# A change to a kernel

A Trainium2 kernel in raw Bass. Each change is traced through the code before it is run; then its result is given, and at the end why.

## The inputs

From the reference program:

~~~python
kernel_name = 'mk_cond_resid_d1_seqx_r8_565f58'
_drawn_inputs = setup_inputs
def setup_inputs(seed: int=0):
    np.random.seed(seed)
    _w = jnp.asarray
    def _rec_inputs():
        import jax
        import jax.numpy as jnp
        _rk = jax.random.key(seed)
        x = -0.0003929 + 0.9999 * jax.random.normal(jax.random.fold_in(_rk, 1), (32, 128, 128), jnp.float32)
        _lenS = 128 - jax.random.randint(jax.random.fold_in(_rk, 7), (32,), 0, max(1, 128 // 4) + 1, jnp.int32)
        _lenS2 = 128 - jax.random.randint(jax.random.fold_in(_rk, 8), (32,), 0, max(1, 128 // 4) + 1, jnp.int32)
        itok_B_0_7 = jax.random.randint(jax.random.fold_in(_rk, 11), (32,), 0, 8, jnp.int32)
        return (x, itok_B_0_7)
    x, itok_B_0_7 = _rec_inputs()
    def _L0_cond_setup():
        import jax, jax.numpy as jnp
        import numpy as np
        B, S, D, F = (32, 64, 128, 512)
        R_COMMON, R_DOMAIN, E = (16, 16, 8)
        ALPHA = 2.0
        def _expert_lora(x, expert_ids, Wa, Wb):
            Ab = Wa[expert_ids]
            Bb = Wb[expert_ids]
            low = jnp.einsum('bsd,brd->bsr', x, Ab)
            return ALPHA * jnp.einsum('bsr,bor->bso', low, Bb)
        key = jax.random.key(seed)
        ks = jax.random.split(key, 12)
        sd = lambda k, shape: jax.random.normal(k, shape, dtype=jnp.float32) * (1.0 / np.sqrt(shape[-1]))
        return {'hidden_states': jax.random.normal(ks[0], (B, S, D), dtype=jnp.float32), 'expert_ids': jax.random.randint(ks[1], (B,), 0, E, dtype=jnp.int32), 'wi': sd(ks[2], (F, D)), 'wo': sd(ks[3], (D, F)), 'common_wi_a': sd(ks[4], (R_COMMON, D)), 'common_wi_b': sd(ks[5], (F, R_COMMON)), 'common_wo_a': sd(ks[6], (R_COMMON, F)), 'common_wo_b': sd(ks[7], (D, R_COMMON)), 'experts_wi_a': sd(ks[8], (E, R_DOMAIN, D)), 'experts_wi_b': sd(ks[9], (F, R_DOMAIN)) * jnp.ones((E, 1, 1)) * 0.0 + sd(ks[9], (E, F, R_DOMAIN)), 'experts_wo_a': sd(ks[10], (E, R_DOMAIN, F)), 'experts_wo_b': sd(ks[11], (E, D, R_DOMAIN))}
    _L0_cond_all = _L0_cond_setup()
    _L0_cond_in = {k: v for k, v in _L0_cond_all.items() if k in ('wi', 'wo', 'common_wi_a', 'common_wi_b', 'common_wo_a', 'common_wo_b', 'experts_wi_a', 'experts_wi_b', 'experts_wo_a', 'experts_wo_b')}
    del _L0_cond_all
    return {'x': x, 'itok_B_0_7': itok_B_0_7, 'L0_cond_wi': _L0_cond_in['wi'], 'L0_cond_wo': _L0_cond_in['wo'], 'L0_cond_common_wi_a': _L0_cond_in['common_wi_a'], 'L0_cond_common_wi_b': _L0_cond_in['common_wi_b'], 'L0_cond_common_wo_a': _L0_cond_in['common_wo_a'], 'L0_cond_common_wo_b': _L0_cond_in['common_wo_b'], 'L0_cond_experts_wi_a': _L0_cond_in['experts_wi_a'], 'L0_cond_experts_wi_b': _L0_cond_in['experts_wi_b'], 'L0_cond_experts_wo_a': _L0_cond_in['experts_wo_a'], 'L0_cond_experts_wo_b': _L0_cond_in['experts_wo_b']}
def setup_inputs(seed=0):
    import zlib
    import numpy as np
    out = dict(_drawn_inputs(seed))
    spreads = {}
    factors = {}
    for name, (base, spread) in spreads.items():
        noise = np.random.default_rng([zlib.crc32(name.encode()), seed]).standard_normal(out[name].shape)
        drawn = base * np.exp(spread * noise) if base else spread * noise
        out[name] = jnp.asarray(drawn.astype(out[name].dtype))
    for name, factor in factors.items():
        out[name] = (out[name] * factor).astype(out[name].dtype)
    return out
~~~

## The kernel

This version passes the check below.

~~~python
import concourse.bass as bass
import concourse.mybir as mybir
B, S, D, F, R, E = 32, 128, 128, 512, 16, 8
ALPHA = 2.0
ROWS = 4
GROUPS = B // ROWS
PAIRS = ROWS // 2
TOK = ROWS * S
CH = F // 128
BLK = 4 * R
P_WI, P_EA, P_MASK, P_END = 0, F, F + E * R, F + E * R + 2
C_IA, C_IB, C_OA, C_OB, C_END = 0, D, D + F, D + 2 * F, 2 * D + 2 * F
def build(nc, x_t, x, ids, packed, common, ei_b, eo_a, eo_b, wo_t, out):
    F32, F32R, I32 = mybir.dt.float32, mybir.dt.float32r, mybir.dt.int32
    ALU, ACT = mybir.AluOpType, mybir.ActivationFunctionType
    from contextlib import ExitStack
    ctx = ExitStack()
    with ctx:
        def sb(name, shape, dt):
            return ctx.enter_context(nc.sbuf_tensor(name, shape, dt))
        def bank(name):
            return ctx.enter_context(nc.psum_tensor(name, [128, 512], F32))
        def sem(name):
            return ctx.enter_context(nc.semaphore(name))
        ids_sb = sb("ids_sb", [1, B], I32)
        xt_sb = sb("xt_sb", [128, GROUPS, TOK], F32)
        x_sb = sb("x_sb", [128, 2, GROUPS // 2, ROWS, D], F32)
        packed_sb = sb("packed_sb", [128, P_END], F32)
        common_sb = sb("common_sb", [R, C_END], F32)
        eo_a_sb = sb("eo_a_sb", [R, E, F], F32)
        eo_b_sb = sb("eo_b_sb", [R, E, D], F32)
        wo_sb = sb("wo_sb", [128, CH, D], F32)
        ei_b_raw = sb("ei_b_raw", [128, PAIRS, F], F32)
        w1 = sb("w1", [128, F], F32)
        w1_hi = sb("w1_hi", [128, F], F32R)
        w1_lo = sb("w1_lo", [128, F], F32R)
        wo_common = sb("wo_common", [128, CH, D], F32)
        w2 = sb("w2", [128, E, CH, D], F32)
        ea_blocks = sb("ea_blocks", [128, E, 2, BLK], F32R)
        pair_a = sb("pair_a", [128, PAIRS, 2, 2 * BLK], F32R)
        ei_b_hi = sb("ei_b_hi", [128, PAIRS, F], F32R)
        pair_b = sb("pair_b", [128, 2, PAIRS, F], F32R)
        x_hi = sb("x_hi", [128, 2, TOK], F32R)
        x_lo = sb("x_lo", [128, 2, TOK], F32R)
        low_hi = sb("low_hi", [128, TOK], F32R)
        low_blocks = sb("low_blocks", [128, 2, PAIRS, 2, S], F32R)
        hidden = sb("hidden", [128, 2, CH, TOK], F32)
        out_sb = sb("out_sb", [128, 2, ROWS, D], F32)
        up_ps = [bank(f"up_ps{c}") for c in range(CH)]
        low_ps = bank("low_ps")
        down_ps = [bank(f"down_ps{p}") for p in range(2)]
        fold_ps = bank("fold_ps")
        w2_ps = [down_ps[1], fold_ps, down_ps[0]]
        ids_in, common_in, packed_in = sem("ids_in"), sem("common_in"), sem("packed_in")
        x0_in, x1_in, xt_in = sem("x0_in"), sem("x1_in"), sem("xt_in")
        eo_in, wo_in = sem("eo_in"), sem("wo_in")
        ei_b_in = [sem(f"ei_b_in{q}") for q in range(PAIRS)]
        w1_product, wo_product, w2_product = sem("w1_product"), sem("wo_product"), sem("w2_product")
        low_product = sem("low_product")
        up_product = sem("up_product")
        down_product = sem("down_product")
        w1_hi_made, ea_hi_made = sem("w1_hi_made"), sem("ea_hi_made")
        x_hi_made = sem("x_hi_made")
        ei_b_hi_made = sem("ei_b_hi_made")
        low_hi_made = sem("low_hi_made")
        hidden_made = sem("hidden_made")
        w1_made, w1_lo_made, ea_made = sem("w1_made"), sem("w1_lo_made"), sem("ea_made")
        wo_common_made, w2_made = sem("wo_common_made"), sem("w2_made")
        x_lo_made = sem("x_lo_made")
        pair_a_made = sem("pair_a_made")
        pair_b_made = sem("pair_b_made")
        low_made = sem("low_made")
        out_made = sem("out_made")
        zeroed = sem("zeroed")
        out_slot = [sem(f"out_slot{p}") for p in range(2)]
        ea = packed_sb[:, P_EA:P_MASK].rearrange("p (e r) -> p e r", e=E)
        ea_blk = ea_blocks[:, :, :, :].rearrange("p e w (b r) -> p e (w b) r", r=R)
        neg_low_mask = packed_sb[:, P_MASK:P_MASK + 1]
        neg_b_mask = packed_sb[:, P_MASK + 1:P_MASK + 2]
        block = ctx.enter_context(nc.Block())
        @block.sync
        def _(sp):
            sp.dma_start(ids_sb[:, :], ids).then_inc(ids_in, 16)
            sp.dma_start(common_sb[:, :], common).then_inc(common_in, 16)
            sp.dma_start(packed_sb[:, :], packed).then_inc(packed_in, 16)
            def gather_ei_b(g, first=False):
                for r in range(ROWS):
                    q = r // 2
                    e = sp.value_load(ids_sb[0:1, bass.ds(g * ROWS + r, 1)], min_val=0, max_val=E - 1)
                    if not first and r % 2 == 0:
                        sp.wait_ge(pair_b_made, g * PAIRS - PAIRS + q + 1)
                    src = bass.AP(ei_b.tensor, e * (R * F), [[0, 4], [F, R], [1, F]])
                    at = BLK * (r % 2)
                    sp.dma_start(ei_b_raw[at:at + BLK, q, :], src).then_inc(ei_b_in[q], 16)
            def store(g, p):
                sp.wait_ge(out_made, g + 1)
                sp.dma_start(out[:, bass.ds(g, 1), :, :].rearrange("t g r d -> t (g r) d"),
                             out_sb[:, p, :, :]).then_inc(out_slot[p], 16)
            sp.wait_ge(ids_in, 16)
            gather_ei_b(0, first=True)
            gather_ei_b(1)
            with sp.Fori(0, (GROUPS - 2) // 2) as i:
                for k in range(2):
                    g = i * 2 + (k + 1)
                    gather_ei_b(g + 1)
                    store(g - 1, k)
            store(GROUPS - 2, 0)
            store(GROUPS - 1, 1)
            for p in range(2):
                sp.wait_ge(out_slot[p], 16 + 16 * (GROUPS // 2))
        @block.gpsimd
        def _(pool):
            pool.memset(ea_blk[:, :, 4:7, :].bitcast(F32), 0.0).then_inc(zeroed, 1)
            pool.memset(low_blocks[:, :, :, :, :].bitcast(F32), 0.0).then_inc(zeroed, 1)
            pool.dma_start(xt_sb[:, 2:GROUPS, :], x_t[:, 2:GROUPS, :]).then_inc(xt_in, 16)
        @block.scalar
        def _(act):
            act.dma_start(xt_sb[:, 0, :], x_t[:, 0, :]).then_inc(x0_in, 16)
            act.dma_start(eo_a_sb[:, :, :], eo_a).then_inc(eo_in, 16)
            act.dma_start(eo_b_sb[:, :, :], eo_b).then_inc(eo_in, 16)
            act.dma_start(wo_sb[:, :, :], wo_t).then_inc(wo_in, 16)
            act.dma_start(xt_sb[:, 1, :], x_t[:, 1, :]).then_inc(x1_in, 16)
            for p in range(2):
                act.dma_start(x_sb[:, p, :, :, :], x[:, p, :, :, :]).then_inc(out_slot[p], 16)
            def split_x(g, p, loaded):
                if loaded is xt_in:
                    act.wait_ge(up_product, g * CH - CH)
                act.wait_ge(loaded, 16)
                act.activation(x_hi[:, p, :], xt_sb[:, bass.ds(g, 1), :].rearrange("p g t -> p (g t)"),
                               ACT.Copy).then_inc(x_hi_made, 1)
            def split_ei_b(g, first=False):
                for q in range(PAIRS):
                    if not first:
                        act.wait_ge(pair_b_made, g * PAIRS - PAIRS + q + 1)
                    act.wait_ge(ei_b_in[q], g * 32 + 32)
                    act.activation(ei_b_hi[:, q, :], ei_b_raw[:, q, :], ACT.Copy).then_inc(ei_b_hi_made, 1)
            def split_low(g, first=False):
                if not first:
                    act.wait_ge(low_made, g * 2)
                act.wait_ge(low_product, g + 1)
                act.activation(low_hi[:, :], low_ps[:, :], ACT.Copy).then_inc(low_hi_made, 1)
            def relu(g, p, c):
                act.wait_ge(up_product, g * CH + c + 1)
                act.activation(hidden[:, p, c, :], up_ps[c][:, :], ACT.Relu).then_inc(hidden_made, 1)
            def group(g, p, loaded=None, prepare=True):
                if prepare:
                    split_x(g + 1, 1 - p, loaded)
                relu(g, p, 0)
                relu(g, p, 1)
                if prepare:
                    split_ei_b(g + 1)
                    split_low(g + 1)
                relu(g, p, 2)
                relu(g, p, 3)
            split_x(0, 0, x0_in)
            act.wait_ge(packed_in, 16)
            act.activation(ea_blk[:, :, 0:3, :],
                           ea.rearrange("p e (o r) -> p e o r", o=1).to_broadcast([128, E, 3, R]),
                           ACT.Copy, scale=ALPHA).then_inc(ea_hi_made, 1)
            act.activation(ea_blk[:, :, 7, :], ea, ACT.Copy, scale=ALPHA).then_inc(ea_hi_made, 1)
            act.wait_ge(w1_made, 1)
            act.activation(w1_hi[:, :], w1[:, :], ACT.Copy).then_inc(w1_hi_made, 1)
            split_low(0, first=True)
            split_ei_b(0, first=True)
            group(0, 0, x1_in)
            with act.Fori(0, (GROUPS - 2) // 2) as i:
                group(i * 2 + 1, 1, xt_in)
                group(i * 2 + 2, 0, xt_in)
            group(GROUPS - 1, 1, prepare=False)
        @block.vector
        def _(dve):
            def low_part_x(g, p):
                dve.wait_ge(x_hi_made, g + 1)
                dve.tensor_tensor(x_lo[:, p, :], xt_sb[:, bass.ds(g, 1), :].rearrange("p g t -> p (g t)"),
                                  x_hi[:, p, :], ALU.subtract).then_inc(x_lo_made, 1)
            def gather_ea(g, first=False):
                for r in range(ROWS):
                    e = dve.value_load(ids_sb[0:1, bass.ds(g * ROWS + r, 1)], min_val=0, max_val=E - 1)
                    if not first and r == 0:
                        dve.wait_ge(low_product, g)
                    dve.tensor_scalar(pair_a[:, r // 2, :, BLK * (r % 2):BLK * (r % 2) + BLK],
                                      ea_blocks[:, bass.ds(e, 1), :, :].rearrange("p e w c -> p (e w) c"),
                                      1.0, None, ALU.mult).then_inc(pair_a_made, 1)
            def blocks_b(g, p):
                for q in range(PAIRS):
                    dve.wait_ge(ei_b_hi_made, g * PAIRS + q + 1)
                    dve.scalar_tensor_tensor(out=pair_b[:, p, q, :], in0=ei_b_hi[:, q, :], scalar=neg_b_mask,
                                             in1=ei_b_raw[:, q, :], op0=ALU.mult, op1=ALU.add)\
                        .then_inc(pair_b_made, 1)
            def blocks_low(g, p):
                dve.wait_ge(low_hi_made, g + 1)
                for h in range(2):
                    at = slice(BLK * h, BLK * h + BLK)
                    dve.scalar_tensor_tensor(
                        out=low_blocks[at, p, :, h, :],
                        in0=low_hi[at, :].rearrange("p (q h t) -> p q h t", q=PAIRS, h=2)[:, :, h, :],
                        scalar=packed_sb[at, P_MASK:P_MASK + 1],
                        in1=low_ps[at, :].rearrange("p (q h t) -> p q h t", q=PAIRS, h=2)[:, :, h, :],
                        op0=ALU.mult, op1=ALU.add).then_inc(low_made, 1)
            def finish(i, p):
                g = i * 2 + p
                dve.wait_ge(out_slot[p], i * 16 + 16)
                dve.wait_ge(down_product, g + 1)
                dve.tensor_tensor(out_sb[:, p, :, :].rearrange("p r d -> p (r d)"), down_ps[p][:, :],
                                  x_sb[:, p, bass.ds(i, 1), :, :].rearrange("p i r d -> p (i r d)"), ALU.add)\
                    .then_inc(out_made, 1)
            def add_w2(e):
                dve.wait_ge(w2_product, e + 1)
                dve.scalar_tensor_tensor(out=w2[:, e, :, :].rearrange("p c d -> p (c d)"),
                                         in0=w2_ps[e % 3][:, :], scalar=ALPHA,
                                         in1=wo_common[:, :, :].rearrange("p c d -> p (c d)"),
                                         op0=ALU.mult, op1=ALU.add).then_inc(w2_made, 1)
            def group(g, p, i):
                low_part_x(g + 1, 1 - p)
                gather_ea(g + 1)
                blocks_b(g + 1, 1 - p)
                blocks_low(g + 1, 1 - p)
                finish(i, 1 - p)
            dve.wait_ge(packed_in, 16)
            dve.wait_ge(w1_product, 1)
            dve.scalar_tensor_tensor(out=w1[:, :], in0=fold_ps[:, :], scalar=ALPHA, in1=packed_sb[:, P_WI:P_EA],
                                     op0=ALU.mult, op1=ALU.add).then_inc(w1_made, 1)
            dve.wait_ge(ea_hi_made, 1)
            dve.scalar_tensor_tensor(out=ea_blk[:, :, 3, :], in0=ea, scalar=ALPHA, in1=ea_blk[:, :, 0, :],
                                     op0=ALU.mult, op1=ALU.subtract).then_inc(ea_made, 1)
            dve.wait_ge(ea_hi_made, 2)
            dve.wait_ge(zeroed, 1)
            dve.wait_ge(ea_made, 1)
            dve.wait_ge(ids_in, 16)
            gather_ea(0, first=True)
            low_part_x(0, 0)
            dve.wait_ge(w1_hi_made, 1)
            dve.tensor_tensor(w1_lo[:, :], w1[:, :], w1_hi[:, :], ALU.subtract).then_inc(w1_lo_made, 1)
            dve.wait_ge(zeroed, 2)
            blocks_low(0, 0)
            blocks_b(0, 0)
            dve.wait_ge(wo_in, 16)
            dve.wait_ge(wo_product, 1)
            dve.scalar_tensor_tensor(out=wo_common[:, :, :].rearrange("p c d -> p (c d)"), in0=down_ps[0][:, :],
                                     scalar=ALPHA, in1=wo_sb[:, :, :].rearrange("p c d -> p (c d)"),
                                     op0=ALU.mult, op1=ALU.add).then_inc(wo_common_made, 1)
            dve.wait_ge(wo_common_made, 1)
            add_w2(0)
            add_w2(1)
            add_w2(2)
            low_part_x(1, 1)
            gather_ea(1)
            add_w2(3)
            add_w2(4)
            blocks_b(1, 1)
            blocks_low(1, 1)
            for e in range(5, E):
                add_w2(e)
            with dve.Fori(0, (GROUPS - 2) // 2) as i:
                group(i * 2 + 1, 1, i)
                group(i * 2 + 2, 0, i)
            finish(GROUPS // 2 - 1, 0)
            finish(GROUPS // 2 - 1, 1)
        @block.tensor
        def _(pe):
            def fold_w2(e):
                if e == 1:
                    pe.wait_ge(w1_made, 1)
                elif e == 2:
                    pe.wait_ge(wo_common_made, 1)
                elif e >= 3:
                    pe.wait_ge(w2_made, e - 2)
                for c in range(CH):
                    last = pe.matmul(w2_ps[e % 3][:, c * D:(c + 1) * D], eo_a_sb[:, e, c * 128:(c + 1) * 128],
                                     eo_b_sb[:, e, :], start=True, stop=True)
                last.then_inc(w2_product, 1)
            def low(g, p, first=False):
                if not first:
                    pe.wait_ge(low_made, g * 2)
                pe.wait_ge(pair_a_made, (g + 1) * ROWS)
                pe.wait_ge(x_lo_made, g + 1)
                for q in range(PAIRS):
                    cols = slice(q * 2 * S, (q + 1) * 2 * S)
                    pe.matmul(low_ps[:, cols], pair_a[:, q, 0, :], x_hi[:, p, cols], start=True, stop=False)
                    last = pe.matmul(low_ps[:, cols], pair_a[:, q, 1, :], x_lo[:, p, cols], start=False, stop=True)
                last.then_inc(low_product, 1)
            def up(g, p, c, first=False):
                if not first:
                    pe.wait_ge(hidden_made, g * CH - CH + c + 1)
                cw = slice(c * 128, (c + 1) * 128)
                pe.matmul(up_ps[c][:, :], w1_hi[:, cw], x_hi[:, p, :], start=True, stop=False)
                pe.matmul(up_ps[c][:, :], w1_hi[:, cw], x_lo[:, p, :], start=False, stop=False)
                pe.matmul(up_ps[c][:, :], w1_lo[:, cw], x_hi[:, p, :], start=False, stop=False)
                if c == 0:
                    pe.wait_ge(low_made, g * 2 + 2)
                    pe.wait_ge(pair_b_made, (g + 1) * PAIRS)
                for q in range(PAIRS):
                    last = pe.matmul(up_ps[c][:, q * 2 * S:(q + 1) * 2 * S], pair_b[:, p, q, cw],
                                     low_blocks[:, p, q, :, :].rearrange("p h t -> p (h t)"),
                                     start=False, stop=(q == PAIRS - 1))
                last.then_inc(up_product, 1)
            def down(g, p, r):
                e = pe.value_load(ids_sb[0:1, bass.ds(g * ROWS + r, 1)], min_val=0, max_val=E - 1)
                if r == 0:
                    pe.wait_ge(hidden_made, (g + 1) * CH)
                for c in range(CH):
                    last = pe.matmul(down_ps[p][:, r * D:(r + 1) * D], hidden[:, p, c, r * S:(r + 1) * S],
                                     w2[:, bass.ds(e, 1), c, :].rearrange("p e d -> p (e d)"),
                                     start=(c == 0), stop=(c == CH - 1))
                if r == ROWS - 1:
                    last.then_inc(down_product, 1)
            def group(g, p, prepare=True):
                for j in range(ROWS):
                    up(g, p, j)
                    down(g - 1, 1 - p, j)
                    if j == 1 and prepare:
                        low(g + 1, 1 - p)
            pe.wait_ge(common_in, 16)
            pe.matmul(fold_ps[:, :], common_sb[:, C_IA:C_IB], common_sb[:, C_IB:C_OA], start=True, stop=True)\
                .then_inc(w1_product, 1)
            for c in range(CH):
                last = pe.matmul(down_ps[0][:, c * D:(c + 1) * D], common_sb[:, C_OA + c * 128:C_OA + (c + 1) * 128],
                                 common_sb[:, C_OB:C_END], start=True, stop=True)
            last.then_inc(wo_product, 1)
            low(0, 0, first=True)
            pe.wait_ge(eo_in, 32)
            fold_w2(0)
            pe.wait_ge(w1_lo_made, 1)
            pe.wait_ge(ids_in, 16)
            up(0, 0, 0, first=True)
            fold_w2(1)
            fold_w2(2)
            up(0, 0, 1, first=True)
            fold_w2(3)
            fold_w2(4)
            low(1, 1)
            up(0, 0, 2, first=True)
            fold_w2(5)
            fold_w2(6)
            up(0, 0, 3, first=True)
            fold_w2(7)
            pe.wait_ge(w2_made, E)
            with pe.Fori(0, (GROUPS - 2) // 2) as i:
                group(i * 2 + 1, 1)
                group(i * 2 + 2, 0)
            group(GROUPS - 1, 1, prepare=False)
            pe.wait_ge(out_made, GROUPS - 2)
            for r in range(ROWS):
                down(GROUPS - 1, 1, r)
def kernel(x, itok_B_0_7, L0_cond_wi, L0_cond_wo, L0_cond_common_wi_a, L0_cond_common_wi_b,
           L0_cond_common_wo_a, L0_cond_common_wo_b, L0_cond_experts_wi_a, L0_cond_experts_wi_b,
           L0_cond_experts_wo_a, L0_cond_experts_wo_b):
    import numpy as np
    import concourse.bacc as bacc
    from concourse.bass_utils import run_bass_kernel_spmd
    def lay(a):
        return np.ascontiguousarray(a)
    x = np.asarray(x)
    row = np.arange(128) % BLK // R
    masks = np.stack([np.where(row == 1, -1.0, 0.0), np.where(row == 2, -1.0, 0.0)], 1).astype(np.float32)
    ei_a = np.asarray(L0_cond_experts_wi_a).reshape(E * R, D)
    eo_a, eo_b = np.asarray(L0_cond_experts_wo_a), np.asarray(L0_cond_experts_wo_b)
    arrays = {
        "x_t": lay(x.reshape(B * S, D).T).reshape(D, GROUPS, TOK),
        "x": lay(x.reshape(GROUPS // 2, 2, ROWS, S, D).transpose(3, 1, 0, 2, 4)),
        "ids": lay(np.asarray(itok_B_0_7).reshape(1, B)),
        "packed": lay(np.concatenate([np.asarray(L0_cond_wi).T, ei_a.T, masks], 1)),
        "common": lay(np.concatenate([np.asarray(L0_cond_common_wi_a), np.asarray(L0_cond_common_wi_b).T,
                                      np.asarray(L0_cond_common_wo_a), np.asarray(L0_cond_common_wo_b).T], 1)),
        "ei_b": lay(np.asarray(L0_cond_experts_wi_b).transpose(0, 2, 1)),
        "eo_a": lay(eo_a.transpose(1, 0, 2)),
        "eo_b": lay(eo_b.transpose(2, 0, 1)),
        "wo_t": lay(np.asarray(L0_cond_wo).T.reshape(CH, 128, D).transpose(1, 0, 2)),
    }
    nc = bacc.Bacc("TRN2", target_bir_lowering=False, num_devices=1)
    args = [nc.dram_tensor(n, a.shape, mybir.dt.from_np(a.dtype), kind="ExternalInput").ap()
            for n, a in arrays.items()]
    args.append(nc.dram_tensor("out", (S, GROUPS, ROWS, D), mybir.dt.float32, kind="ExternalOutput").ap())
    build(nc, *args)
    result = run_bass_kernel_spmd(nc, [arrays], core_ids=[0])
    return lay(result.results[0]["out"].reshape(S, B, D).transpose(1, 0, 2))
~~~

## The check

Each version is built for the chip and then run in the instruction-level simulator with its race detector on. The run must end, and the outputs must be finite and agree with the reference within bounds. A version can fail by a data race, a semaphore race, a deadlock, NaN or inf, wrong values, a read of memory that it has not written, or a refusal by the build. The simulator fills memory that was never written with NaN and refuses most reads of bytes that still belong to an earlier tile.

## Change 1, to the kernel above

~~~diff
--- before.py
+++ after.py
@@ -30,14 +30,14 @@
         eo_a_sb = sb("eo_a_sb", [R, E, F], F32)
         eo_b_sb = sb("eo_b_sb", [R, E, D], F32)
         wo_sb = sb("wo_sb", [128, CH, D], F32)
-        ei_b_raw = sb("ei_b_raw", [128, PAIRS, F], F32)
+        ei_b_raw = sb("ei_b_raw", [128, 2, PAIRS, F], F32)
         w1 = sb("w1", [128, F], F32)
         w1_hi = sb("w1_hi", [128, F], F32R)
         w1_lo = sb("w1_lo", [128, F], F32R)
         wo_common = sb("wo_common", [128, CH, D], F32)
         w2 = sb("w2", [128, E, CH, D], F32)
         ea_blocks = sb("ea_blocks", [128, E, 2, BLK], F32R)
-        pair_a = sb("pair_a", [128, PAIRS, 2, 2 * BLK], F32R)
+        pair_a = sb("pair_a", [128, 2, PAIRS, 2, 2 * BLK], F32R)
         ei_b_hi = sb("ei_b_hi", [128, PAIRS, F], F32R)
         pair_b = sb("pair_b", [128, 2, PAIRS, F], F32R)
         x_hi = sb("x_hi", [128, 2, TOK], F32R)
@@ -54,7 +54,7 @@
         ids_in, common_in, packed_in = sem("ids_in"), sem("common_in"), sem("packed_in")
         x0_in, x1_in, xt_in = sem("x0_in"), sem("x1_in"), sem("xt_in")
         eo_in, wo_in = sem("eo_in"), sem("wo_in")
-        ei_b_in = [sem(f"ei_b_in{q}") for q in range(PAIRS)]
+        ei_b_in = [[sem(f"ei_b_in{p}{q}") for q in range(PAIRS)] for p in range(2)]
         w1_product, wo_product, w2_product = sem("w1_product"), sem("wo_product"), sem("w2_product")
         low_product = sem("low_product")
         up_product = sem("up_product")
@@ -80,46 +80,66 @@
         block = ctx.enter_context(nc.Block())
         @block.sync
         def _(sp):
+            sp.dma_start(common_sb[:, :], common).then_inc(common_in, 16)
             sp.dma_start(ids_sb[:, :], ids).then_inc(ids_in, 16)
-            sp.dma_start(common_sb[:, :], common).then_inc(common_in, 16)
-            sp.dma_start(packed_sb[:, :], packed).then_inc(packed_in, 16)
-            def gather_ei_b(g, first=False):
+            def gather_ei_b(g, p):
                 for r in range(ROWS):
                     q = r // 2
                     e = sp.value_load(ids_sb[0:1, bass.ds(g * ROWS + r, 1)], min_val=0, max_val=E - 1)
-                    if not first and r % 2 == 0:
-                        sp.wait_ge(pair_b_made, g * PAIRS - PAIRS + q + 1)
                     src = bass.AP(ei_b.tensor, e * (R * F), [[0, 4], [F, R], [1, F]])
                     at = BLK * (r % 2)
-                    sp.dma_start(ei_b_raw[at:at + BLK, q, :], src).then_inc(ei_b_in[q], 16)
+                    sp.dma_start(ei_b_raw[at:at + BLK, p, q, :], src).then_inc(ei_b_in[p][q], 16)
             def store(g, p):
                 sp.wait_ge(out_made, g + 1)
                 sp.dma_start(out[:, bass.ds(g, 1), :, :].rearrange("t g r d -> t (g r) d"),
                              out_sb[:, p, :, :]).then_inc(out_slot[p], 16)
             sp.wait_ge(ids_in, 16)
-            gather_ei_b(0, first=True)
-            gather_ei_b(1)
-            with sp.Fori(0, (GROUPS - 2) // 2) as i:
+            gather_ei_b(0, 0)
+            gather_ei_b(1, 1)
+            sp.wait_ge(pair_b_made, PAIRS)
+            gather_ei_b(2, 0)
+            with sp.Fori(0, (GROUPS - 4) // 2) as i:
                 for k in range(2):
-                    g = i * 2 + (k + 1)
-                    gather_ei_b(g + 1)
-                    store(g - 1, k)
-            store(GROUPS - 2, 0)
-            store(GROUPS - 1, 1)
+                    g = i * 2 + (k + 3)
+                    sp.wait_ge(pair_b_made, g * PAIRS - PAIRS)
+                    gather_ei_b(g, 1 - k)
+                    store(g - 3, k)
+            sp.wait_ge(pair_b_made, (GROUPS - 2) * PAIRS)
+            gather_ei_b(GROUPS - 1, 1)
+            for g in range(GROUPS - 4, GROUPS):
+                store(g, g % 2)
             for p in range(2):
                 sp.wait_ge(out_slot[p], 16 + 16 * (GROUPS // 2))
         @block.gpsimd
         def _(pool):
             pool.memset(ea_blk[:, :, 4:7, :].bitcast(F32), 0.0).then_inc(zeroed, 1)
             pool.memset(low_blocks[:, :, :, :, :].bitcast(F32), 0.0).then_inc(zeroed, 1)
+            def gather_ea(g, p):
+                for r in range(ROWS):
+                    e = pool.value_load(ids_sb[0:1, bass.ds(g * ROWS + r, 1)], min_val=0, max_val=E - 1)
+                    pool.tensor_copy(pair_a[:, p, r // 2, :, BLK * (r % 2):BLK * (r % 2) + BLK],
+                                     ea_blocks[:, bass.ds(e, 1), :, :].rearrange("p e w c -> p (e w) c"))\
+                        .then_inc(pair_a_made, 1)
+            pool.wait_ge(ids_in, 16)
+            pool.wait_ge(ea_hi_made, 2)
+            pool.wait_ge(ea_made, 1)
+            gather_ea(0, 0)
             pool.dma_start(xt_sb[:, 2:GROUPS, :], x_t[:, 2:GROUPS, :]).then_inc(xt_in, 16)
+            gather_ea(1, 1)
+            with pool.Fori(0, (GROUPS - 2) // 2) as i:
+                for k in range(2):
+                    g = i * 2 + (k + 2)
+                    pool.wait_ge(low_product, g - 1)
+                    gather_ea(g, k)
         @block.scalar
         def _(act):
+            act.dma_start(packed_sb[:, :], packed).then_inc(packed_in, 16)
             act.dma_start(xt_sb[:, 0, :], x_t[:, 0, :]).then_inc(x0_in, 16)
             act.dma_start(eo_a_sb[:, :, :], eo_a).then_inc(eo_in, 16)
             act.dma_start(eo_b_sb[:, :, :], eo_b).then_inc(eo_in, 16)
             act.dma_start(wo_sb[:, :, :], wo_t).then_inc(wo_in, 16)
             act.dma_start(xt_sb[:, 1, :], x_t[:, 1, :]).then_inc(x1_in, 16)
+            act.wait_ge(eo_in, 32)
             for p in range(2):
                 act.dma_start(x_sb[:, p, :, :, :], x[:, p, :, :, :]).then_inc(out_slot[p], 16)
             def split_x(g, p, loaded):
@@ -128,12 +148,12 @@
                 act.wait_ge(loaded, 16)
                 act.activation(x_hi[:, p, :], xt_sb[:, bass.ds(g, 1), :].rearrange("p g t -> p (g t)"),
                                ACT.Copy).then_inc(x_hi_made, 1)
-            def split_ei_b(g, first=False):
+            def split_ei_b(g, p, nth, first=False):
                 for q in range(PAIRS):
                     if not first:
                         act.wait_ge(pair_b_made, g * PAIRS - PAIRS + q + 1)
-                    act.wait_ge(ei_b_in[q], g * 32 + 32)
-                    act.activation(ei_b_hi[:, q, :], ei_b_raw[:, q, :], ACT.Copy).then_inc(ei_b_hi_made, 1)
+                    act.wait_ge(ei_b_in[p][q], nth * 32)
+                    act.activation(ei_b_hi[:, q, :], ei_b_raw[:, p, q, :], ACT.Copy).then_inc(ei_b_hi_made, 1)
             def split_low(g, first=False):
                 if not first:
                     act.wait_ge(low_made, g * 2)
@@ -142,13 +162,13 @@
             def relu(g, p, c):
                 act.wait_ge(up_product, g * CH + c + 1)
                 act.activation(hidden[:, p, c, :], up_ps[c][:, :], ACT.Relu).then_inc(hidden_made, 1)
-            def group(g, p, loaded=None, prepare=True):
+            def group(g, p, nth=None, loaded=None, prepare=True):
                 if prepare:
                     split_x(g + 1, 1 - p, loaded)
                 relu(g, p, 0)
                 relu(g, p, 1)
                 if prepare:
-                    split_ei_b(g + 1)
+                    split_ei_b(g + 1, 1 - p, nth)
                     split_low(g + 1)
                 relu(g, p, 2)
                 relu(g, p, 3)
@@ -161,11 +181,11 @@
             act.wait_ge(w1_made, 1)
             act.activation(w1_hi[:, :], w1[:, :], ACT.Copy).then_inc(w1_hi_made, 1)
             split_low(0, first=True)
-            split_ei_b(0, first=True)
-            group(0, 0, x1_in)
+            split_ei_b(0, 0, 1, first=True)
+            group(0, 0, 1, x1_in)
             with act.Fori(0, (GROUPS - 2) // 2) as i:
-                group(i * 2 + 1, 1, xt_in)
-                group(i * 2 + 2, 0, xt_in)
+                group(i * 2 + 1, 1, i + 2, xt_in)
+                group(i * 2 + 2, 0, i + 2, xt_in)
             group(GROUPS - 1, 1, prepare=False)
         @block.vector
         def _(dve):
@@ -173,19 +193,11 @@
                 dve.wait_ge(x_hi_made, g + 1)
                 dve.tensor_tensor(x_lo[:, p, :], xt_sb[:, bass.ds(g, 1), :].rearrange("p g t -> p (g t)"),
                                   x_hi[:, p, :], ALU.subtract).then_inc(x_lo_made, 1)
-            def gather_ea(g, first=False):
-                for r in range(ROWS):
-                    e = dve.value_load(ids_sb[0:1, bass.ds(g * ROWS + r, 1)], min_val=0, max_val=E - 1)
-                    if not first and r == 0:
-                        dve.wait_ge(low_product, g)
-                    dve.tensor_scalar(pair_a[:, r // 2, :, BLK * (r % 2):BLK * (r % 2) + BLK],
-                                      ea_blocks[:, bass.ds(e, 1), :, :].rearrange("p e w c -> p (e w) c"),
-                                      1.0, None, ALU.mult).then_inc(pair_a_made, 1)
             def blocks_b(g, p):
                 for q in range(PAIRS):
                     dve.wait_ge(ei_b_hi_made, g * PAIRS + q + 1)
                     dve.scalar_tensor_tensor(out=pair_b[:, p, q, :], in0=ei_b_hi[:, q, :], scalar=neg_b_mask,
-                                             in1=ei_b_raw[:, q, :], op0=ALU.mult, op1=ALU.add)\
+                                             in1=ei_b_raw[:, p, q, :], op0=ALU.mult, op1=ALU.add)\
                         .then_inc(pair_b_made, 1)
             def blocks_low(g, p):
                 dve.wait_ge(low_hi_made, g + 1)
@@ -212,7 +224,6 @@
                                          op0=ALU.mult, op1=ALU.add).then_inc(w2_made, 1)
             def group(g, p, i):
                 low_part_x(g + 1, 1 - p)
-                gather_ea(g + 1)
                 blocks_b(g + 1, 1 - p)
                 blocks_low(g + 1, 1 - p)
                 finish(i, 1 - p)
@@ -223,11 +234,6 @@
             dve.wait_ge(ea_hi_made, 1)
             dve.scalar_tensor_tensor(out=ea_blk[:, :, 3, :], in0=ea, scalar=ALPHA, in1=ea_blk[:, :, 0, :],
                                      op0=ALU.mult, op1=ALU.subtract).then_inc(ea_made, 1)
-            dve.wait_ge(ea_hi_made, 2)
-            dve.wait_ge(zeroed, 1)
-            dve.wait_ge(ea_made, 1)
-            dve.wait_ge(ids_in, 16)
-            gather_ea(0, first=True)
             low_part_x(0, 0)
             dve.wait_ge(w1_hi_made, 1)
             dve.tensor_tensor(w1_lo[:, :], w1[:, :], w1_hi[:, :], ALU.subtract).then_inc(w1_lo_made, 1)
@@ -244,7 +250,6 @@
             add_w2(1)
             add_w2(2)
             low_part_x(1, 1)
-            gather_ea(1)
             add_w2(3)
             add_w2(4)
             blocks_b(1, 1)
@@ -276,8 +281,8 @@
                 pe.wait_ge(x_lo_made, g + 1)
                 for q in range(PAIRS):
                     cols = slice(q * 2 * S, (q + 1) * 2 * S)
-                    pe.matmul(low_ps[:, cols], pair_a[:, q, 0, :], x_hi[:, p, cols], start=True, stop=False)
-                    last = pe.matmul(low_ps[:, cols], pair_a[:, q, 1, :], x_lo[:, p, cols], start=False, stop=True)
+                    pe.matmul(low_ps[:, cols], pair_a[:, p, q, 0, :], x_hi[:, p, cols], start=True, stop=False)
+                    last = pe.matmul(low_ps[:, cols], pair_a[:, p, q, 1, :], x_lo[:, p, cols], start=False, stop=True)
                 last.then_inc(low_product, 1)
             def up(g, p, c, first=False):
                 if not first:
~~~

### Trace

1. The hunks in order.
- Buffers: `ei_b_raw` and `pair_a` gain a leading dimension of 2.
- Semaphores: `ei_b_in` becomes four semaphores `[p][q]`.
- Sync queue: `common` goes first, `packed` leaves, `gather_ei_b(g, p)` loses its inner wait, and the loop is re-phased to run three groups ahead.
- Pool queue: takes over `gather_ea`, a 6-group loop and `value_load` of `ids_sb`. The `xt_sb` load moves behind `gather_ea(0, 0)`.
- Scalar queue: loads `packed`, waits `eo_in` 32 before the `x_sb` loads, and `split_ei_b` takes `p, nth`.
- Vector queue: `gather_ea` goes, with its waits on `low_product`, `ea_hi_made` 2, `zeroed` 1, `ea_made` 1 and `ids_in`. `blocks_b` reads `ei_b_raw[:, p, q, :]`.
- Tensor queue: `low` reads `pair_a[:, p, q, ...]`.

2. Space: `ei_b_raw` goes from 4 to 8 KiB per partition and `pair_a` from 2 to 4 KiB. The large buffers are `xt_sb`, `x_sb`, `eo_a_sb`, `w2` and `hidden`, 16 KiB each. With the rest the sum is near 145 KiB, far under about 208.

3. Sync gather slots. Group 0 goes to p 0, group 1 to p 1. Then `sp.wait_ge(pair_b_made, PAIRS)` is 2, and group 2 goes to p 0. The loop has 2 trips: g = 3 (k 0, slot 1), 4 (slot 0), 5 (slot 1), 6 (slot 0), with waits 4, 6, 8, 10. Afterwards wait 12 and group 7 in slot 1. Does each wait cover both readers of the slot? For g = 3 the value 4 means `blocks_b(1)` is complete, and it waited on `ei_b_hi_made`, which follows the scalar copy of the same raw slot. Both readers are covered.

4. `ei_b_in[p][q]`: two DMAs of 16 per group give 32. Group 1 uses nth 1 from `group(0, 0, 1, x1_in)`. In the loop, i = 0 prepares group 2 (slot 0) and group 3 (slot 1) with nth 2, wait 64. The last trip, i = 2, prepares groups 6 and 7 with nth 4, wait 128. Slot 0 serves 0, 2, 4, 6 and slot 1 serves 1, 3, 5, 7, so 128 is the exact total. Could increments of group 3 satisfy the wait for group 1? They are issued only after `pair_b_made` 4, which follows that wait. Each wait sees its own full count, as the Trainium skill's DMA page demands of a shared completion semaphore.

5. Stores: `store(g - 3, k)` gives store(0,0), (1,1), (2,0), (3,1), then 4 to 7 with `g % 2`. Does the later store block the vector engine? `finish` of group 2 happens in vector `group(3)` and needs store 0, which sits behind `gather_ei_b(3)` with wait 4, met in the prologue. `finish` of group 3 is in `group(4)` and needs store 1, behind wait 6, met in `group(1)`. `finish` of group 5 is in `group(6)` and needs store 3, behind wait 10, met in `group(3)`. `finish` of group 6 needs store 4, behind wait 12. In the other direction, gather 4 stands behind store 0, which `group(1)` releases, while `blocks_b(4)` is in `group(3)`. No cycle. The final count is 16 + 64 = 80 per slot, matching the closing wait.

6. Prologue cycle check. Pool waits `ids_in`, `ea_hi_made` 2, `ea_made` 1. Scalar reaches those activations after `x0_in`, `eo_in` and `packed_in`, all loads. Vector gives `ea_made` after `w1_product`, which needs only `common_in`. Pool then gathers, PE's `low(0)` gets `pair_a_made` 4, and the pool DMA follows. `xt_in` is first needed in scalar `group(1)`. No cycle.

7. `pair_a` reuse: g = 2 waits `low_product` 1, so `low(0)`, the last reader of slot 0, is complete. g = 7 waits 6, so `low(5)` is complete. `pair_a_made` reaches 32 and `low(7)` waits 32. Slots match: pool g = 2 uses k 0, and PE `low(g + 1, 1 - p)` gives slot 0 for group 2.

8. Vector lost `wait_ge(low_product, g)`. Did that also protect `pair_b` or `x_lo`? In `group(g)`, `low_part_x(g + 1)` waits `x_hi_made` g + 2, and scalar's `split_x(g + 1)` in the loop waited `up_product` 4g. So all of `up(g - 1)`, the last reader of those slots, is done. For g = 3 that is 12 = groups 0, 1, 2. For group 1 the slots are fresh. `low_blocks` is written after `low_hi_made`, itself after `low_product`. Closed.

9. `down_ps` reuse in PE `group(g)`: `down(g - 1)` overwrites the bank `finish` of g - 3 read. `up(g, p, 0)` waits `low_made` 2g + 2, from `blocks_low(g)`, which stands behind that `finish` on the FIFO vector engine. The removed gather was not part of this chain.

10. Operand legality: pool `tensor_copy` has SBUF operands only, output [128, 2, 64] and input `p (e w) c` [128, 2, 64], both F32R. Pool touches no PSUM. The `ids_in` wait precedes its `value_load`.

11. Who writes what the pool copy reads? `ea_blocks` per expert has eight 16-wide pieces: 0 to 2 and 7 by scalar (`ea_hi_made` 2), 3 by vector (`ea_made` 1), and 4 to 6 by pool's own `memset(ea_blk[:, :, 4:7, :]...).then_inc(zeroed, 1)`. The copy takes both w halves, so it reads pieces 4 to 6. Is the copy ordered after the memset? The removed `dve.wait_ge(zeroed, 1)` was that edge, and pool has no wait on `zeroed`.

12. Could another wait carry it? `ea_hi_made` comes from scalar and `ea_made` from vector, and neither engine waits on `zeroed` beforehand. Vector's `wait_ge(zeroed, 2)` comes later, ahead of `blocks_low(0, 0)`, and leads back to nothing pool waits on before `gather_ea(0, 0)`. So only program order on pool remains.

13. Is program order enough? The Trainium skill's GPSIMD page says completion does not hold back the next Pool instruction; staleness is described for partitions of a different core, while here each core reads its own 16 partitions, and a second memset intervenes. On silicon the bytes are probably right. The detector is a separate matter: vector had `ea_made` waited by vector itself directly before its gather, and `wo_common_made` likewise, so same-engine write-then-read pairs in this code carry a semaphore. The new pool pair is the only such pair without one. The Trainium skill does not say whether the detector exempts pool.

14. Weighing: slots, counts, values and cycles all close. The one open place is the pool memset of pieces 4 to 6 read by the first pool `tensor_copy` with no wait on `zeroed`. If same-engine pairs count, this is met at the first gather on every schedule and is reported as a data race. If pool's order is accepted, nothing else stands against a pass. The forecast leans to the race, with real doubt.

Verdict before the run: it fails with a data race (chance of passing: 39 in 100).

### Result

The version failed with a data race.

~~~text
RaceCondition: Single-core race (core 0)
READ(ea_blocks) without proper synchronization with prior op WRITE(ea_blocks) which is Pool instruction #5, but this READ is only synchronized with Pool instructions through #4.
Prior Instruction I-492 :  PL Memset out=[dt.float32@ea_blocks_set+64:[[1024, 128], [128, 8], [1, 48]]] mode=Const constant=0  update:S[zeroed]++1
Current Instruction I-506 :  PL TensorCopy out=[dt.float32r@pair_a_set:[[1024, 128], [128, 2], [1, 64]]] in=[dt.float32r@ea_blocks_set:R[Pool_tmp_511][[1024, 128], [1, 128]]]  update:S[pair_a_made]++1
~~~

## Trying a fix

Step 11 found this fault: I-492, Pool instruction #5, is the first memset, and I-506 is the `tensor_copy` reading `ea_blocks`, synchronized only through #4. The pool queue must wait on `zeroed` before `gather_ea(0, 0)`; the value 2 counts both memsets, its final total.

~~~diff
--- before.py
+++ after.py
@@ -122,4 +122,5 @@
                         .then_inc(pair_a_made, 1)
             pool.wait_ge(ids_in, 16)
+            pool.wait_ge(zeroed, 2)
             pool.wait_ge(ea_hi_made, 2)
             pool.wait_ge(ea_made, 1)
~~~

The wait stands before every pool gather, so each copy follows the completed memset of pieces 4 to 6. Both increments come from earlier pool instructions that wait on nothing, so no cycle arises, and no count or buffer changes. A hidden second fault could lie in the re-phased gathers or the two `pair_a` slots, but their waits cover the last readers: `pair_b_made` reaches the needed group and `low_product` releases each slot. A pass is likely. Chance of passing: 88 in 100.

The patched version passed the check.

The run confirms that the wait on `zeroed` clears the reported race and that no second fault stops the check; the patched version was not run on a chip. The patch cures the fault and keeps the whole change. It gives up only possible overlap of `gather_ea(0, 0)` with the `low_blocks` memset, whose bytes that gather does not read. A value of 1 would cover the needed memset, untested there.

## Why change 1 failed

The message decides the case: pool's queue order alone does not count as synchronization. In the passing kernel `dve.wait_ge(zeroed, 1)` protected the gather.

On a chip this pair should be harmless. The GPSIMD page warns about partitions that a different core wrote. Memset and copy both start at partition 0 over 128 partitions, so each core reads what it wrote. No chip run shows it.

The trace in hindsight. The forecast was right, at 39 in 100 for a pass. Steps 11 and 12 decided it. Step 13 left open whether the detector exempts pool, and it leaned on how other same-engine pairs in the code are guarded. The message settles that doubt: under this checker the pair needs a wait. The closings of steps 3 to 9 on slots, counts and cycles fit the patched version, which adds only the one wait and passes.

To carry over. When a reader moves to the engine that wrote its bytes, check that the wait on the writer's semaphore moves too, or that another wait or an explicit drain before the read already follows the write. Under this checker pool's queue order does not replace it, and on the chip the GPSIMD page requires it where a different Q7 core wrote the partitions.
